# A change to a kernel

A Trainium2 kernel in Tile. Each change is traced through the code before it is run; then its result is given, and at the end why.

## The inputs

From the reference program:

~~~python
kernel_name = 'mk_gnn_resnorm_d1_gnn_r8_859a8e'
_drawn_inputs = setup_inputs
def setup_inputs(seed: int=0):
    np.random.seed(seed)
    _w = jnp.asarray
    def _rec_inputs():
        import jax
        import jax.numpy as jnp
        _gk = jax.random.key(seed)
        x = -0.0003713 + 1 * jax.random.normal(jax.random.fold_in(_gk, 1), (12500, 128), jnp.float32)
        src = jax.random.randint(jax.random.fold_in(_gk, 2), (200000,), 0, 12500, jnp.int32)
        dst = jax.random.randint(jax.random.fold_in(_gk, 3), (200000,), 0, 12500, jnp.int32)
        _o = jnp.argsort(dst, stable=True)
        src = src[_o]
        dst = dst[_o]
        edge_type_8 = jax.random.randint(jax.random.fold_in(_gk, 12), (200000,), 0, 8, jnp.int32)
        return (x, src, dst, edge_type_8)
    x, src, dst, edge_type_8 = _rec_inputs()
    def _L0_gnn_setup():
        import jax, jax.numpy as jnp
        import numpy as np
        N_NODES = 12500
        N_EDGES = 200000
        HIDDEN = 128
        N_REL = 8
        N_BASES = 8
        N_LAYERS = 2
        def _rgcn_conv(x, src, dst, et, basis, comp, root, bias):
            W = jnp.einsum('rb,bio->rio', comp, basis)
            xw = jnp.einsum('ni,rio->nro', x, W)
            msgs = xw[src, et]
            seg = dst * N_REL + et
            summed = jax.ops.segment_sum(msgs, seg, num_segments=N_NODES * N_REL)
            cnt = jax.ops.segment_sum(jnp.ones((msgs.shape[0],), x.dtype), seg, num_segments=N_NODES * N_REL)
            mean = summed / jnp.maximum(cnt, 1.0)[:, None]
            agg = mean.reshape(N_NODES, N_REL, HIDDEN).sum(axis=1)
            return agg + x @ root + bias
        key = jax.random.key(seed)
        ks = jax.random.split(key, 8)
        x = jax.random.normal(ks[0], (N_NODES, HIDDEN), dtype=jnp.float32)
        edge_index = jax.random.randint(ks[1], (2, N_EDGES), 0, N_NODES, dtype=jnp.int64)
        edge_type = jax.random.randint(ks[2], (N_EDGES,), 0, N_REL, dtype=jnp.int64)
        s = 1.0 / np.sqrt(HIDDEN)
        basis = jax.random.normal(ks[3], (N_LAYERS, N_BASES, HIDDEN, HIDDEN), dtype=jnp.float32) * s
        comp = jax.random.normal(ks[4], (N_LAYERS, N_REL, N_BASES), dtype=jnp.float32) * (1.0 / np.sqrt(N_BASES))
        root = jax.random.normal(ks[5], (N_LAYERS, HIDDEN, HIDDEN), dtype=jnp.float32) * s
        bias = jnp.zeros((N_LAYERS, HIDDEN), dtype=jnp.float32)
        return {'x': x, 'edge_index': edge_index, 'edge_type': edge_type, 'basis': basis, 'comp': comp, 'root': root, 'bias': bias}
    _L0_gnn_all = _L0_gnn_setup()
    _L0_gnn_in = {k: v for k, v in _L0_gnn_all.items() if k in ('basis', 'comp', 'root', 'bias')}
    del _L0_gnn_all
    return {'x': x, 'src': src, 'dst': dst, 'edge_type_8': edge_type_8, 'L0_gnn_basis': _L0_gnn_in['basis'], 'L0_gnn_comp': _L0_gnn_in['comp'], 'L0_gnn_root': _L0_gnn_in['root'], 'L0_gnn_bias': _L0_gnn_in['bias']}
def setup_inputs(seed=0):
    import zlib
    import numpy as np
    out = dict(_drawn_inputs(seed))
    spreads = {'L0_gnn_bias': (0.0, 0.1)}
    factors = {}
    for name, (base, spread) in spreads.items():
        noise = np.random.default_rng([zlib.crc32(name.encode()), seed]).standard_normal(out[name].shape)
        drawn = base * np.exp(spread * noise) if base else spread * noise
        out[name] = jnp.asarray(drawn.astype(out[name].dtype))
    for name, factor in factors.items():
        out[name] = (out[name] * factor).astype(out[name].dtype)
    return out
~~~

## The kernel

This version passes the check below. Parts that the changes do not touch are left out, as marked.

~~~python
from contextlib import ExitStack
import concourse.bass as bass
import concourse.tile as tile
from concourse import mybir
from concourse.masks import make_identity
from concourse._compat import with_exitstack
F32 = mybir.dt.float32
F16 = mybir.dt.float16
I32 = mybir.dt.int32
BF16 = mybir.dt.bfloat16
AF = mybir.ActivationFunctionType
ALU = mybir.AluOpType
AX = mybir.AxisListType
PSUM = bass.MemoryType.PSUM
DRAM = bass.MemoryType.DRAM
P_MAX = 128
@with_exitstack
def general_path(
    ctx: ExitStack,
    tc: tile.TileContext,
    x: bass.AP,
    src: bass.AP,
# ... lines 23 to 29 left out
):
    nc = tc.nc
    P = 128
    N, D = x.shape
    E = src.shape[0]
    L, NB = basis.shape[0], basis.shape[1]
    R = comp.shape[1]
    NT = (N + P - 1) // P
    G = 4
    NACC = 2
    T = -(-E // (P * G)) * G
    NG = T // G
    FULL = E // T
    TAIL = E - FULL * T
    ROWS = NT * P * R
    SPARE = N * R + R
    assert SPARE + P <= ROWS and D == P and FULL == P - 1 and R * NT <= 1024
    const = ctx.enter_context(tc.tile_pool(name="g_const", bufs=1))
    dram = ctx.enter_context(tc.tile_pool(name="g_dram", bufs=1, space=DRAM))
    src_i = const.tile([P, T], I32, name="src_i")
    key_f = const.tile([P, T], F32, name="key_f")
    lo_h = const.tile([P, T], F16, name="lo_h")
    hk_f = const.tile([P, T], F32, name="hk_f")
    pad0 = 96
    with tc.tile_pool(name="g_edges", bufs=1) as ep:
        dst_i = ep.tile([P, T], I32, name="dst_i")
        et_i = ep.tile([P, T], I32, name="et_i")
        for dst_t, a, fill in ((src_i, src, 0), (dst_i, dst, N), (et_i, et, 0)):
            nc.vector.memset(dst_t[pad0:P, TAIL:], fill)
            for p0, p1 in ((0, 112), (112, FULL)):
                nc.sync.dma_start(dst_t[p0:p1, :], a[p0 * T:p1 * T].rearrange("(p t) -> p t", t=T))
            nc.sync.dma_start(dst_t[FULL:P, :TAIL], a[FULL * T:E].rearrange("(p t) -> p t", p=1))
        ia = ep.tile([P, T], I32, name="ia")
        fa = ep.tile([P, T], F32, name="fa")
        etf = ep.tile([P, T], F32, name="etf")
# ... lines 65 to 69 left out
        ib = ep.tile([P, T], I32, name="ib")
        fb = ep.tile([P, T], F32, name="fb")
# ... lines 72 to 74 left out
    ident = const.tile([P, P], F32, name="ident")
    make_identity(nc, ident)
    jmp = const.tile([P, P], I32, name="jmp")
    nc.gpsimd.iota(jmp, pattern=[[1, P]], base=0, channel_multiplier=-1)
    earlier = const.tile([P, P], F32, name="earlier")
    nc.vector.tensor_scalar(earlier, jmp, 0.0, None, op0=ALU.is_lt)
    lo_io = const.tile([P, P], F16, name="lo_io")
    nc.gpsimd.iota(lo_io, pattern=[[1, P]], base=0, channel_multiplier=0,
                   allow_small_or_imprecise_dtypes=True)
    hk_io = const.tile([P, NT * R], F16, name="hk_io")
    nc.gpsimd.iota(hk_io, pattern=[[1, NT * R]], base=0, channel_multiplier=0,
                   allow_small_or_imprecise_dtypes=True)
    spare = const.tile([P, 1], F32, name="spare")
    nc.gpsimd.iota(spare, pattern=[[0, 1]], base=SPARE, channel_multiplier=1,
                   allow_small_or_imprecise_dtypes=True)
    eps = const.tile([P, 1], F32, name="eps")
    nc.vector.memset(eps, 1e-5)
    FREE = ROWS * D // P
    ZC = FREE // 14
    accs = [[dram.tile([ROWS, D], F32, name=f"acc{l}_{i}") for i in range(NACC)] for l in range(L)]
    h1_d = dram.tile([N, D], F32, name="h1_d")
    def zero(l, zeros):
        for c in range(FREE // ZC):
            for i in range(NACC):
                flat = accs[l][i].rearrange("(p k) f -> p (k f)", p=P)
                nc.sync.dma_start(flat[:, c * ZC:(c + 1) * ZC], zeros)
    w_sb = const.tile([P, L, R + 1, D], F32, name="w_sb")
    bias_sb = const.tile([P, L, D], F32, name="bias_sb")
    x_sb = const.tile([P, NT, D], F32, name="x_sb")
    h1_sb = const.tile([P, NT, D], F32, name="h1_sb")
    inv = const.tile([P, NT * R], F32, name="inv")
    idx = const.tile([P, T], I32, name="idx")
    def weights():
        with tc.tile_pool(name="g_wload", bufs=1) as wp:
            comp_sb = wp.tile([P, L * R * NB], F32, name="comp_sb")
# ... lines 110 to 113 left out
            for l in range(L):
                b_sb = wp.tile([P, NB, D], F32, name="b_sb")
# ... lines 116 to 125 left out
        NF = N // P
# ... lines 127 to 131 left out
    def edges(l, table, cnt):
        AHEAD = 3
        with ExitStack() as es:
            gp = es.enter_context(tc.tile_pool(name=f"g_gp{l}", bufs=AHEAD + 2))
            wk = es.enter_context(tc.tile_pool(name=f"g_wk{l}", bufs=2))
            pk_p = es.enter_context(tc.tile_pool(name=f"g_pk{l}", bufs=3, space=PSUM))
            pa_p = es.enter_context(tc.tile_pool(name=f"g_pa{l}", bufs=3, space=PSUM))
            rows = {}
            def gather(g):
                rows[g] = gp.tile([P, G, D], F32, name="rows")
                for j in range(G):
                    t = g * G + j
                    nc.gpsimd.indirect_dma_start(
                        out=rows[g][:, j, :], out_offset=None, in_=table,
                        in_offset=bass.IndirectOffsetOnAxis(ap=src_i[:, t:t + 1], axis=0))
            for g in range(min(AHEAD, NG)):
                gather(g)
            for g in range(NG):
                ts = slice(g * G, (g + 1) * G)
                pk = pk_p.tile([P, G, P], F32, name="pk")
# ... lines 152 to 154 left out
                same = wk.tile([P, G, P], F32, name="same", bufs=3)
                nc.vector.tensor_tensor(same, pk, key_f[:, ts].unsqueeze(2).to_broadcast([P, G, P]),
                                        op=ALU.is_equal)
                if l == 0:
                    dup = wk.tile([P, G, P], F32, name="dup")
                    nc.vector.tensor_tensor(dup, same, earlier[:, None, :].to_broadcast([P, G, P]),
                                            op=ALU.mult)
                    n_dup = wk.tile([P, G], F32, name="n_dup")
                    nc.vector.tensor_reduce(n_dup, dup, axis=AX.X, op=ALU.max)
                    off = wk.tile([P, G], F32, name="off")
# ... lines 165 to 167 left out
                    lo1 = wk.tile([P, G, P], F16, name="lo1")
# ... lines 169 to 171 left out
                    hk1 = wk.tile([P, G, NT * R], F16, name="hk1")
# ... lines 173 to 182 left out
                pa = pa_p.tile([P, G, D], F32, name="pa")
                for j in range(G):
                    nc.tensor.matmul(pa[:, j, :], same[:, j, :], xg[:, j, :], start=True, stop=True)
                sums = gp.tile([P, G, D], F32, name="sums")
# ... lines 187 to 189 left out
                for j in range(G):
                    t = g * G + j
                    nc.gpsimd.indirect_dma_start(
                        out=accs[l][t % NACC],
                        out_offset=bass.IndirectOffsetOnAxis(ap=idx[:, t:t + 1], axis=0),
                        in_=sums[:, j, :], in_offset=None, compute_op=ALU.add)
    def nodes(l, h_sb):
        last = l == L - 1
        with ExitStack() as es:
            sp = es.enter_context(tc.tile_pool(name=f"g_sp{l}", bufs=2))
            wk = es.enter_context(tc.tile_pool(name=f"g_nw{l}", bufs=2))
            pt_p = es.enter_context(tc.tile_pool(name=f"g_pt{l}", bufs=2, space=PSUM))
            po_p = es.enter_context(tc.tile_pool(name=f"g_po{l}", bufs=2, space=PSUM))
            for nt in range(NT):
# ... lines 204 to 206 left out
                for i in range(NACC):
                    si = sp.tile([P, R * D], F32, name=f"s{i}")
# ... lines 209 to 211 left out
                diag = wk.tile([P, R, P], F32, name="diag")
# ... lines 213 to 215 left out
                mT = wk.tile([P, R + 1, P], F32, name="mT")
                for r0 in range(0, R + 1, 4):
                    r1 = min(r0 + 4, R + 1)
                    pt = pt_p.tile([P, 4, P], F32, name=f"pt{r0}", bufs=2)
# ... lines 220 to 227 left out
                po = po_p.tile([P, D], F32, name="po")
                for r in range(R + 1):
                    nc.tensor.matmul(po[:n], mT[:, r, :n], w_sb[:, l, r, :], start=(r == 0), stop=(r == R))
                y = wk.tile([P, D], F32, name="y")
                nc.vector.tensor_add(y[:n], po[:n], bias_sb[:n, l, :])
                h_new = wk.tile([P, D], F32, name="h_new") if last else h1_sb[:, nt, :]
# ... lines 234 to 238 left out
                v = wk.tile([P, D], F32, name="v")
                nc.vector.tensor_add(v[:n], h_new[:n], x_sb[:n, nt, :])
                st = wk.tile([P, nc.vector.BN_STATS_DIM], F32, name="st")
                nc.vector.bn_stats(st[:n], v[:n])
                mv = wk.tile([P, nc.vector.BN_AGGR_DIM], F32, name="mv")
                nc.vector.bn_aggr(mv[:n], st[:n])
                rs = wk.tile([P, 1], F32, name="rs")
                nc.scalar.activation(rs[:n], mv[:n, 1:2], AF.Sqrt, bias=eps[:n])
                nc.vector.reciprocal(rs[:n], rs[:n])
                o = wk.tile([P, D], F32, name="o")
                nc.vector.tensor_scalar(o[:n], v[:n], mv[:n, 0:1], rs[:n], op0=ALU.subtract, op1=ALU.mult)
                nc.scalar.dma_start(out[n0:n0 + n, :], o[:n])
    with tc.tile_pool(name="g_cntp", bufs=1, space=PSUM) as cp:
        cnt = cp.tile([P, 2, 512], F32, name="cnt")
        with tc.tile_pool(name="g_zp", bufs=1) as zp:
            zeros = zp.tile([P, ZC], F32, name="zeros")
# ... lines 255 to 266 left out
class Plan:
    def __init__(self, tc, lanes):
        nc = tc.nc
        self.engines = {"PE": nc.tensor, "ACT": nc.scalar, "DVE": nc.vector, "POOL": nc.gpsimd, "SP": nc.sync}
        self.sems = {e: tc.alloc_semaphore(f"s_{e}") for e in self.engines}
        self.lanes = {}
        for kind, n in lanes.items():
            for i in range(n):
                self.sems[kind, i] = tc.alloc_semaphore(f"s_{kind}{i}")
# ... lines 276 to 282 left out
    def mark(self, eng):
        self.signals[eng].add(self.count[eng])
# ... lines 285 to 287 left out
        def need(d, op):
            proc, at = self.ops[op][0:2]
            d[proc] = max(d.get(proc, 0), at)
# ... lines 291 to 360 left out
    def landed(self, stores):
        for p in self.last:
            if (p[0] in ("hw", "aq")) == stores:
                self.engines["SP"].wait_ge(self.sems[p], self.count[p])
class Ring:
    def __init__(self, pool, n, shape, dtype, name):
        self.name, self.at = name, 0
        self.tiles = n if pool is None else [pool.tile(shape, dtype, name=f"{name}{i}") for i in range(n)]
    def take(self):
        i = self.at
        self.at = (i + 1) % len(self.tiles)
        return self.tiles[i], (self.name, i)
# ... lines 373 to 386 left out
):
    nc = tc.nc
    P = 128
    N, D = x.shape
    E = src.shape[0]
    L, NB = basis.shape[0], basis.shape[1]
    R = comp.shape[1]
    NT = (N + P - 1) // P
    K = P // R
    T = -(-E // P)
    LAST = E - (T - 1) * P
    B = -(-T // P)
    BF = T // P
    TL = T - BF * P
    Q = 8
    NQ = -(-T // Q)
    G = 8
    NG = -(-T // G)
    GB = P // G
    HALO = 48
    C = P + 2 * HALO
    W = P + HALO
    S4 = 4
    AHEAD = 5
    CLOSE = 2
    LATE = 6
    H = R // 2
    S = 8
    GN = P * S
    NX = -(-N // GN)
    HA = 24
    FIRST = 10
    TABLE = 50
    SOLO = 50
    FLAG = 100
    SOON = 16
    LAG = 3
    DONE = NT - 4
    FULL = NQ - 4
    assert D == P and R * K == P and B == BF + 1 and 1 < TL and LAST < P and BF % 4 == 0 and Q == G and N % 2 == 0
    assert FULL == NQ - 4
    main = slice(HALO, HALO + P)
    const = ctx.enter_context(tc.tile_pool(name="const", bufs=1))
    dram = ctx.enter_context(tc.tile_pool(name="dram", bufs=1, space=DRAM))
    psum = ctx.enter_context(tc.tile_pool(name="psum", bufs=1, space=PSUM))
    def keep(shape, dtype, name):
        return const.tile(shape, dtype, name=name)
    y_d = dram.tile([N * R, D], F32, name="y_d")
    w_d = dram.tile([L, R * D, D], F32, name="w_d")
    idx = keep([P, B * P], I32, "idx")
    idy = keep([P, B * P], I32, "idy")
    kr = keep([P, B * P], F32, "kr")
    w = keep([P, B * P], F32, "w")
    near = keep([P, B * P], F32, "near")
    pos = keep([P, B, 2 * R], F32, "pos")
    w_sb = keep([P, L, R + 1, D], F32, "w_sb")
    bias_t = keep([P, L], F32, "bias_t")
    eps = keep([P, 1], F32, "eps")
    ones = keep([P, 1], F32, "ones")
    ident = keep([P, P], F32, "ident")
    id_h = keep([P, P], F16, "id_h")
    jmp = keep([P, P], I32, "jmp")
    iota_f = keep([P, 2 * P], F32, "iota_f")
    part = keep([P, 1], I32, "part")
    over = {}
    at = HA * P
    def early(n, dtype, name, cells):
        nonlocal at
        over[name] = (at, at + n, cells)
        at += n
        return lambda arena: arena[:, over[name][0]:over[name][1]].bitcast(dtype)
    eq_f = [early(S4 * 4 * C // 2, F16, f"eq{i}", [("eq", i, s) for s in range(S4)]) for i in range(2)]
    low_f = early(4 * C, I32, "low", ["low"])
    key_f = early(4 * C // 2, F16, "key", ["key"])
    b_f = early(L * NB * D, F32, "b_sb", [("b_sb", l) for l in range(L)])
    src_f = early(B * P, I32, "src_i", [("src", b) for b in range(B)] + [("src", BF, 1), ("pad", "src")])
    tu_f = [early(4 * P, F32, f"tu{i}", [("tu", i)] + [("tu", i, b) for b in range(4)]) for i in range(3)]
    dx_f = early(B * C, I32, "dx", [("dx", b) for b in range(B)] + [("dx", 0, n) for n in (1, 2, 3)]
                 + [("dx", BF, 1), ("pad", "dx")])
    ex_f = early(B * C, I32, "ex", [("ex", b) for b in range(B)] + [("ex", 0, n) for n in (1, 2, 3)]
                 + [("ex", BF, 1), ("pad", "ex")])
    arena = keep([P, max(at, NT * P)], F32, "arena")
    hT = arena[:, :NT * P]
    dx, ex = (f(arena).rearrange("p (b c) -> p b c", b=B) for f in (dx_f, ex_f))
    src_i = src_f(arena).rearrange("p (b c) -> p b c", b=B)
    b_sb = b_f(arena).rearrange("p (l c) -> p l c", l=L)
    key = key_f(arena).rearrange("p (b c) -> p b c", b=4)
    low = low_f(arena).rearrange("p (b c) -> p b c", b=4)
    turns = Ring(None, [f(arena).rearrange("p (b c) -> p b c", b=4) for f in tu_f], None, None, "tu")
    eqs = Ring(None, [f(arena).rearrange("p (s b c) -> p s b c", s=S4, b=4) for f in eq_f], None, None, "eq")
    def h_cells(j):
        return [("h", j)] + [c for a, b, cells in over.values() if a < (j + 1) * P and b > j * P for c in cells]
    comp_sb = keep([P, L * R * NB], F32, "comp_sb")
    first = keep([P, B], F32, "first")
    mine = keep([P, GB], F32, "mine")
    base = keep([P, B, GB // 2, 2], F32, "base")
    small = {n: keep([P, 1], t, n) for n, t in (
        ("nb_i", I32), ("nb_n", F32), ("p_in", I32), ("p_inf", F32), ("p_g", I32), ("p_gf", F32),
        ("p_r", I32), ("p_rf", F32), ("p_b", I32), ("p_bf", F32))}
    pick = keep([P, NB + K], F32, "pick")
    mix = keep([P, L * R], F32, "mix")
    mixer = keep([P, L * R, K], F32, "mixer")
    sel = keep([P, G, K], F32, "sel")
    spread = keep([P, B, GB], F32, "spread")
    rows_r = Ring(const, AHEAD + 2, [P, Q, D], F32, "rows")
    dm_t = keep([P, 2, Q * 2 * P], F32, "dm")
    sT_r = Ring(const, 2, [P, R, G, K], F32, "sT")
    pl_r = Ring(const, 3, [P, 2 * P], F32, "pl")
    ys_r = Ring(const, 4, [P, D], F32, "ys")
    carry_r = Ring(const, 2, [P, P], F32, "carry")
    id_k = keep([P, P], F32, "id_k")
    id_r = keep([P, P], F32, "id_r")
    nfirst = keep([P, B], F32, "nfirst")
    yr_r = Ring(const, 2, [P, R, D], F32, "y_row")
    xg_r = Ring(const, 2, [P, S, D], F32, "x_g")
    wide_r = Ring(const, 2, [P, GN], F32, "wide")
    st_r = Ring(const, 2, [P, S, nc.vector.BN_STATS_DIM + nc.vector.BN_AGGR_DIM + 1], F32, "st")
    bank = psum.tile([P, 4 * P], I32, name="cols")
    cols = bank[:, :P].bitcast(F16)
    key_p = bank[:, P:P + 2 * W].bitcast(F16).rearrange("p (b c) -> p b c", b=4)
    s_b = [(psum.tile([P, 4, P], F32, name=f"s{i}"), ("ps", i)) for i in range(2)]
    y_full = (psum.tile([P, 4, P], F32, name="y"), ("py", 0))
    y_b = [(y_full[0][:, 0, :], y_full[1])]
    po_b = [(psum.tile([P, 4, P], F32, name=f"po{i}"), ("po", i)) for i in range(2)]
    pt_b = (psum.tile([P, 4, P], F32, name="pt"), ("pt", 0))
    ct_b = (psum.tile([P, 4, P], F32, name="ct"), ("ct", 0))
    y_b.append((ct_b[0][:, 0, :], ct_b[1]))
    fails = keep([P, B + 4], F32, "fails")
    fix = keep([P, 3], F32, "fix")
    fix_i = keep([P, 1], I32, "fix_i")
    real = keep([P, B], F32, "real")
    part_f = keep([P, 1], F32, "part_f")
    span = keep([P, B], F32, "span")
    lsp = keep([P, 2], F32, "lsp")
    off = keep([P, B], F32, "off")
    o2 = keep([P, B], F32, "o2")
    nb_f = keep([1, 1], F32, "nb_f")
    plan = Plan(tc, {"hw": 8, "aq": 4, "gq": 4})
    plan.seen, plan.last = {}, {}
    def vec(emit, reads=(), writes=()):
        plan.add("DVE", emit, reads, writes)
    def act(emit, reads=(), writes=()):
        plan.add("ACT", emit, reads, writes)
    def pe(emit, reads=(), writes=()):
        plan.add("PE", emit, reads, writes)
    def pool(emit, reads=(), writes=()):
        plan.add("POOL", emit, reads, writes)
    def load(out_t, in_t, reads=(), writes=(), q="SP"):
        e = nc.sync if q == "SP" else nc.scalar
        plan.add(q, lambda: e.dma_start(out_t, in_t), reads, writes, lane="hw" if q == "SP" else "aq")
    def copy(out_t, in_t, reads, writes):
        act(lambda: nc.scalar.activation(out_t, in_t, AF.Copy), reads, writes)
    def vcopy(out_t, in_t, reads, writes):
        vec(lambda: nc.vector.tensor_copy(out_t, in_t), reads, writes)
    def in_turn(emits):
        def emit():
            for e in emits:
                last = e()
            return last
        return emit
    rows_g = {}
    def floats(t, n):
        return t[:, n * P:(n + 1) * P]
    mixer_f = mixer.rearrange("p m k -> p (m k)")
    fix_rows, fix_dm = jmp.bitcast(F32), mixer_f
    fix_rows_c, fix_dm_c = ["jmp"], ["mixer"]
    y_done = [("y_d", j) for j in range(NT - 2)] + [("y_d", j, k) for j in (NT - 2, NT - 1) for k in (0, 1)]
    def gather(l, q):
        if q >= NQ:
            return
        t, cell = rows_r.take()
        rows_g[l, q] = (t, cell)
        ids = idx if l == 0 else idy
        b = q * Q // P
        reads = [("idy" if l else "idx", b)]
        if l == 0 and q == 0:
            reads = [("idx0", 0), ("idx0", Q // 2)]
        if l == 1 and q == 0:
            reads += y_done[:DONE]
        if l == 1 and q == SOON // Q:
            reads += y_done + ["fix_i"]
        table_t = x if l == 0 else y_d[:DONE * P * R, :] if q < SOON // Q else y_d
        fixes = l == 1 and q == SOON // Q
        def some(i0, i1):
            def emit():
                ins = []
                if fixes:
                    ins.append(nc.gpsimd.indirect_dma_start(
                        out=fix_rows, out_offset=None, in_=y_d,
                        in_offset=bass.IndirectOffsetOnAxis(ap=fix_i[:, 0:1], axis=0)))
                for i in range(i0, i1):
                    ins.append(nc.gpsimd.indirect_dma_start(
                        out=t[:, i - q * Q, :], out_offset=None, in_=table_t,
                        in_offset=bass.IndirectOffsetOnAxis(ap=ids[:, i:i + 1], axis=0)))
                return ins
            return emit
        i0, n = q * Q, in_quad(q)
        after = [("done", l)] if q >= NQ - LATE else []
        if q == NQ - 2:
            for h in range(2):
                plan.add("POOL", some(i0 + h * 4, i0 + h * 4 + 4), reads, [cell + (h,)], lane="gq", n=4, after=after)
        elif l == 1 and q == NQ - 1:
            for i in range(n):
                plan.add("POOL", some(i0 + i, i0 + i + 1), reads, [cell + (i,)], lane="gq", n=1, after=after)
        else:
            plan.add("POOL", some(i0, i0 + n), reads,
                     [cell + (0,), cell + (1,)] + (fix_rows_c if fixes else []), lane="gq",
                     n=n + fixes, after=after)
    def gathers(l, o):
        if o + AHEAD < NQ - LATE:
            gather(l, o + AHEAD)
        elif NQ - LATE <= o + CLOSE < NQ:
            gather(l, o + CLOSE)
        return o + CLOSE == NQ - 1
    def mixers():
        for op, val, a, f in ((ALU.logical_shift_right, 4, "p_b", "p_bf"), (ALU.bitwise_and, K - 1, "p_r", "p_rf")):
            vec(lambda op=op, val=val, a=a: nc.vector.tensor_single_scalar(small[a], part, val, op=op), ["part"], [a])
            vec(lambda a=a, f=f: nc.vector.tensor_copy(small[f], small[a]), [a], [f])
        vec(lambda: nc.vector.tensor_scalar(pick[:, :NB], iota_f[:, :NB], small["p_bf"], None, op0=ALU.is_equal),
            ["iota", "p_bf"], ["pick0"])
        vec(lambda: nc.vector.tensor_scalar(pick[:, NB:NB + K], iota_f[:, :K], small["p_rf"], None, op0=ALU.is_equal),
            ["iota", "p_rf"], ["pick1"])
        c3 = comp_sb.rearrange("p (m b) -> p m b", b=NB)
        vec(lambda: nc.vector.tensor_tensor(c3, c3, pick[:, None, :NB].to_broadcast([P, L * R, NB]), op=ALU.mult),
            ["pick0"], ["comp"])
        vec(lambda: nc.vector.tensor_reduce(mix, c3, axis=AX.X, op=ALU.add), ["comp"], ["mix"])
        vec(lambda: nc.vector.tensor_tensor(mixer, mix.unsqueeze(2).to_broadcast([P, L * R, K]),
                                            pick[:, None, NB:NB + K].to_broadcast([P, L * R, K]), op=ALU.mult),
            ["mix", "pick1"], ["mixer"])
    def weights(l, banks):
        o, oc = yr_r.tiles[l], ("y_row", l)
        of = o.rearrange("p r d -> p (r d)")
        for h in range(2):
            b, bc = banks[h]
            pe(lambda b=b, h=h: nc.tensor.matmul(b.rearrange("p t d -> p (t d)"),
                                                 mixer[:, l * R:(l + 1) * R, :].rearrange("p r k -> p (r k)"),
                                                 b_sb[:, l, h * 4 * P:(h + 1) * 4 * P], start=True, stop=True),
               ["mixer", ("b_sb", l)], [bc])
            copy(of[:, h * 4 * P:(h + 1) * 4 * P], b.rearrange("p t d -> p (t d)"), [bc], [oc + (h,)])
        load(w_d[l].rearrange("(p i) o -> p (i o)", i=R), of, [oc + (0,), oc + (1,)], [("w_d", l)])
        load(w_sb[:, l, :R, :], w_d[l].rearrange("(r i) o -> i r o", r=R), [("w_d", l)], [("w", l, r) for r in range(R)])
    def rows(a, t0, n, c0, c1):
        return bass.AP(tensor=a.tensor, offset=a.offset + t0 * P + c0, ap=[[P, n], [1, c1 - c0]])
    def blocks(a, b0, b1, c0, c1):
        return bass.AP(tensor=a.tensor, offset=a.offset + b0 * P * P + c0,
                       ap=[[P, P], [P * P, b1 - b0], [1, c1 - c0]])
    groups = [(0, 1)] + [(b, min(b + 4, B)) for b in range(1, B, 4)]
    def load_ends(b0, b1):
        for q, a, t, nm in (("ACT", dst, dx, "dx"), ("SP", et, ex, "ex")):
            load(t[:, b0:min(b1, BF), :], blocks(a, b0, min(b1, BF), -HALO, P + HALO), [],
                 [(nm, b) for b in range(b0, min(b1, BF))], q)
            if b1 == B:
                load(t[:TL - 1, BF, :], rows(a, BF * P, TL - 1, -HALO, P + HALO), [("pad", nm)], [(nm, BF)], q)
                load(t[TL - 1:TL, BF, :HALO + LAST], rows(a, T - 1, 1, -HALO, LAST), [("pad", nm)],
                     [(nm, BF, 1)], q)
    def ends(nm, b0, b1):
        return [(nm, b) for b in range(b0, b1)] + ([(nm, BF, 1)] if b1 == B else [])
    def start():
        for q, t in (("SP", 0), ("ACT", Q // 2)):
            load(idx[:, t:t + Q // 2], bass.AP(tensor=src.tensor, offset=src.offset + t * P,
                                               ap=[[1, P], [P, Q // 2], [1, 1]]), [], [("idx0", t)], q)
        load(src_i[:, 0, :], rows(src, 0, P, 0, P), [], [("src", 0)], "ACT")
        pool(lambda: nc.gpsimd.iota(jmp, pattern=[[1, P]], base=0, channel_multiplier=-1), [], ["jmp"])
        pool(lambda: nc.gpsimd.iota(part, pattern=[[0, 1]], base=0, channel_multiplier=1), [], ["part"])
        pool(lambda: nc.gpsimd.iota(iota_f, pattern=[[1, 2 * P]], base=0, channel_multiplier=0,
                                    allow_small_or_imprecise_dtypes=True), [], ["iota"])
        pool(lambda: nc.gpsimd.iota(dx[:, BF, :], pattern=[[1, C]], base=N - (TL - 1) * P - HALO - LAST,
                                    channel_multiplier=P), [], [("pad", "dx")])
        vec(lambda: nc.vector.memset(dx[0:1, 0, :HALO], -1), [], [("dx", 0)])
        vec(lambda: nc.vector.memset(ex[0:1, 0, :HALO], R), [], [("ex", 0)])
        vec(lambda: nc.vector.memset(src_i[:, BF, :], 0), [], [("pad", "src")])
        vec(lambda: nc.vector.memset(ex[:, BF, :], R), [], [("pad", "ex")])
        vec(lambda: nc.vector.tensor_scalar(ident, jmp, 0.0, None, op0=ALU.is_equal), ["jmp"], ["ident"])
        for q, a, t, nm in (("ACT", dst, dx, "dx"), ("SP", et, ex, "ex")):
            load(t[0:1, 0, HALO:], rows(a, 0, 1, 0, P + HALO), [], [(nm, 0, 1)], q)
            load(t[1:113, 0, :], rows(a, 1, 112, -HALO, P + HALO), [], [(nm, 0, 2)], q)
            load(t[113:P, 0, :], rows(a, 113, P - 113, -HALO, P + HALO), [], [(nm, 0, 3)], q)
        load(src_i[:, 1:BF, :], blocks(src, 1, BF, 0, P), [], [("src", b) for b in range(1, BF)])
        load(src_i[:TL - 1, BF, :], rows(src, BF * P, TL - 1, 0, P), [("pad", "src")], [("src", BF)])
        load(src_i[TL - 1:TL, BF, :LAST], rows(src, T - 1, 1, 0, LAST), [("pad", "src")], [("src", BF, 1)])
        load(comp_sb, bass.AP(tensor=comp.tensor, offset=comp.offset, ap=[[0, P], [1, L * R * NB]]), [],
             ["comp"], "ACT")
        load(b_sb[:, 0], basis[0].rearrange("b (h i) o -> (b h) (i o)", i=R), [], [("b_sb", 0)])
        load_ends(*groups[1])
        for l in range(L):
            load(w_sb[:, l, R, :], root[l], [], [("w", l, R)], "ACT")
        for l in range(L):
            load(bias_t[:, l:l + 1], bass.AP(tensor=bias.tensor, offset=bias.offset + l * D, ap=[[1, P], [1, 1]]), [],
                 [("bias_t", l)], "ACT")
        load(b_sb[:, 1], basis[1].rearrange("b (h i) o -> (b h) (i o)", i=R), [], [("b_sb", 1)])
        for g in groups[2:]:
            load_ends(*g)
    def turned(by, dst_t, name, src_t, src_c, b0, b1, skip=0):
        pt, pc = pt_b
        nb = b1 - b0
        def emit():
            for b in range(nb):
                last = nc.tensor.transpose(pt[:, b, :], src_t[:, b, :], ident)
            return last
        pe(emit, [src_c, "ident"], [pc])
        o = dst_t[:, b0 * P + skip:b1 * P]
        i = pt[:, :nb, :].rearrange("p b t -> p (b t)")[:, skip:]
        cells = [(name, b) for b in range(b0, b1)]
        if by == "ACT":
            copy(o, i, [pc], cells)
# ... lines 692 to 696 left out
        def emit():
            for b in range(nb):
                for i, (t, _, m, _) in enumerate(parts):
                    last = nc.tensor.matmul(pt[:, b, :], t[:, b, :], m, start=(i == 0), stop=(i == len(parts) - 1))
            return last
# ... lines 702 to 709 left out
    def sources(b0, b1):
        t, c = turns.take()
        vec(lambda: nc.vector.tensor_copy(t[:, :b1 - b0, :], src_i[:, b0:b1, :]), ends("src", b0, b1), [c])
        turned("DVE", idx, "idx", t, c, b0, b1, Q if b0 == 0 else 0)
# ... lines 714 to 742 left out
            def emit(ss=ss, eq=eq, s0=s0):
                for s in ss:
                    nc.tensor.matmul(ct[:, :nb, :], id_h, eq[:, s - s0, :nb, main], start=(s == 1), stop=False)
                    last = nc.tensor.matmul(ct[:, :nb, :], id_h, eq[:, s - s0, :nb, HALO - s:HALO + P - s],
                                            start=False, stop=(s == HALO - 1))
                return last
# ... lines 749 to 779 left out
        def emit():
            for b in range(nb):
                last = nc.tensor.transpose(pt[:, b, :], nr[:, b, :], ident)
            return last
# ... lines 784 to 886 left out
        def count():
            for j in range(SOON):
                nc.tensor.matmul(pt[:, 0, j:SOON], every, f[:, :SOON - j], start=(j == 0), stop=False)
            return nc.tensor.matmul(pt[:, 0, :SOON], after_me, f, start=False, stop=True)
# ... lines 891 to 905 left out
            def collect(half=half, hots=hots):
                for i in range(Q):
                    last = nc.tensor.matmul(pt[:, 0, :3], hots[i // 4][0][:, i % 4, :], vals[:, half * Q + i, :],
                                            start=(i == 0), stop=(i == Q - 1))
                return last
# ... lines 911 to 921 left out
    def check_all():
        pt, pc = pt_b
        pb = pt.rearrange("p b t -> p (b t)")
        pe(lambda: nc.tensor.matmul(pb[0:1, :B + 4], ones, fails, start=True, stop=True),
           ["ones"] + [("fails", b) for b in range(B + 4)], [pc])
        vec(lambda: nc.vector.tensor_reduce(nb_f, pb[0:1, :B + 4], axis=AX.X, op=ALU.max), [pc], ["nb_f"])
        vec(lambda: nc.vector.tensor_copy(bad, nb_f), ["nb_f"], ["bad"])
    def rows_of(j):
        return min(P, N - j * P)
    def tiles_of(g):
        return min(G, T - g * G)
    def in_quad(q):
        return min(Q, T - q * Q)
    dms, sT, ys, pl, ym = {}, {}, {}, {}, {}
    acc, carry, vs, xs, xT, wide = {}, {}, {}, {}, {}, {}
    def slot_hots(q):
        t, c = dms2[q] = dm2_r.take()
        i0 = q * Q
        vec(in_turn([lambda i=i: nc.vector.tensor_scalar(
            t[:, i, :], cols[:, :2 * K], kr[:, i0 + i:i0 + i + 1], w[:, i0 + i:i0 + i + 1], op0=ALU.is_equal,
            op1=ALU.mult) for i in range(Q)]),
            ["cols", "rel", ("wt", q * Q // P)], new(c))
    def slot_place(q):
        o, oc = pl[q] = pl2_r.take()
        vec(lambda: nc.vector.tensor_scalar(o, cols, pos[:, q // (2 * R), q % (2 * R):q % (2 * R) + 1], None,
                                            op0=ALU.is_equal),
            ["cols", "pos"], new(oc))
    def onehot(l, q, g=None):
        if l == 1:
            for p in range(q - LAG, FULL if q == FULL + 1 else q - LAG + 1):
                if 0 <= p < FULL and p not in pl:
                    slot_place(p)
            plan.mark("DVE")
        if l == 1 and q < FULL:
            slot_hots(q)
            plan.mark("DVE")
# ... lines 958 to 995 left out
    def shape_of(n):
        m = min(GN, N - n * GN)
        return (P, S) if m == GN else (m // 2, 2)
    def in_rows(a, n):
        p, k = shape_of(n)
        return a[n * GN:n * GN + p * k, :].rearrange("(p s) d -> p (s d)", s=k)
    ends_at = [(j, rows_of(j)) for j in range((NX - 1) * S, NT)]
    assert len(ends_at) == 2
    def load_x(n):
        if n >= NX:
            return
        p, k = shape_of(n)
        t, c = xs[n] = xg_r.take()
        if n == NX - 1:
            for s, (j, p) in enumerate(ends_at):
                load(t[:p, s, :], x[j * P:j * P + p, :], [], [c])
            return
        load(t[:p, :k, :].rearrange("p s d -> p (s d)"), in_rows(x, n), [], [c])
    def by_slot(t, n):
        p, k = shape_of(n)
        return t[:, :p * k].rearrange("f (p s) -> f s p", s=k)
# ... lines 1017 to 1020 left out
        def first_step():
            t, c = xs[n]
            if h == 0:
                xT[n] = wide_r.take()
            def emit():
                for s in range(m):
                    r = ends_at[s][1] if n == NX - 1 else p
                    last = nc.tensor.transpose(pt[:, s, :r], t[:r, 4 * h + s, :], ident[:r, :r])
                return last
            pe(emit, [c, "ident"], [pc])
        def second_step(copy=copy):
            o, oc = xT[n]
            if n == NX - 1:
                for s, (_, r) in enumerate(ends_at):
                    copy(o[:, s * P:s * P + r], pt[:, s, :r], [pc], [oc + (s,)])
                return
            copy(by_slot(o, n)[:, 4 * h:4 * h + m, :], pt[:, :m, :p], [pc], [oc + (h,)])
        return first_step, second_step
    def x_cols(j):
        n = rows_of(j)
        o, oc = xT[j * P // GN]
        return o[:, j * P % GN:j * P % GN + n], [oc + (0,), oc + (1,)]
    def two_blocks(g):
        return (g + 1) // 2 - 1
# ... lines 1045 to 1048 left out
        def some(i0, i1):
            def emit():
                for i in range(i0, i1):
                    last = nc.tensor.matmul(s_b[i // 4][0][:, i % 4, :], t[:, i, :],
                                            d[:, i, :], start=True, stop=True)
                return last
            return emit
# ... lines 1056 to 1061 left out
    def take_means(o, half=None):
        n = in_quad(o)
        if o not in sT:
            sT[o] = sT_r.take()
        t, c = sT[o]
        for h in range(-(-n // 4)) if half is None else (half,):
            m = min(4, n - 4 * h)
            s, sc = s_b[h]
            copy(t[:, :, 4 * h:4 * h + m, :].rearrange("p r t k -> p t r k"),
                 s[:, :m, :].rearrange("p t (r k) -> p t r k", k=K), [sc], [c + (h,)])
    def product(g):
        nt = tiles_of(g)
        m = nt * K
        t, c = sT.pop(g)
        y, yc = ym[g] = y_b[0]
        def emit():
            for r in range(R):
                last = nc.tensor.matmul(y[:m], t[:, r, :nt, :].rearrange("p t k -> p (t k)"), w_sb[:, 0, r, :],
                                        start=(r == 0), stop=(r == R - 1))
            return last
        pe(emit, [c + (0,), c + (1,)] + [("w", 0, r) for r in range(R)], [yc])
    def take_product(g):
        m = tiles_of(g) * K
        y, yc = ym.pop(g)
        o, oc = ys[g] = ys_r.take()
        copy(o[:m], y[:m], [yc], [oc])
# ... lines 1088 to 1103 left out
        def emit():
            ins = nc.tensor.matmul(a, o[:m], t[:m], start=opens, stop=last and not root_in)
            if root_in:
                ins = nc.tensor.matmul(a[:, :rows_of(k)], w_sb[:, 0, R, :], xt, start=False, stop=last)
            return ins
# ... lines 1109 to 1145 left out
        def carry_step():
            if k + 1 < NT:
                a, ac = acc[k]
                nt, ncell = carry[k + 1] = carry_r.take()
                vec(lambda: nc.vector.tensor_scalar(nt, a[:, P:], bias_t[:, l:l + 1], None, op0=ALU.add),
                    [ac, ("bias_t", l)], [ncell])
# ... lines 1152 to 1158 left out
            def first_step():
                pe(lambda: nc.tensor.matmul(hb[:n].rearrange("p r d -> p (r d)"), hT[:, j * P:j * P + n],
                                            w_sb[:, 1, k * H:(k + 1) * H, :].rearrange("p r d -> p (r d)"),
                                            start=True, stop=True),
                   [("h", j)] + [("w", 1, r) for r in range(k * H, (k + 1) * H)], [bc])
            def second_step(copy=copy):
                if split and k == 1:
                    vec(lambda: nc.vector.tensor_copy(yr[:n, H:, :], hb[:n]), [bc], [yrc + (k,)])
                else:
                    copy(yr[:n, k * H:(k + 1) * H, :], hb[:n], [bc], [yrc + (k,)])
                if split:
                    load(y_d[j * P * R:(j * P + n) * R, :].rearrange("(p r) d -> p r d", r=R)[:, k * H:(k + 1) * H, :],
                         yr[:n, k * H:(k + 1) * H, :], [yrc + (k,)], [("y_d", j, k)])
                elif k == 1:
                    stores.append(lambda: load(
                        y_d[j * P * R:(j * P + n) * R, :].rearrange("(p r) d -> p (r d)", r=R),
                        yr[:n].rearrange("p r d -> p (r d)"), [yrc + (0,), yrc + (1,)], [("y_d", j)], "ACT"))
# ... lines 1176 to 1192 left out
    def home(where, n, *cell):
        a = taken[where]
        taken[where] += n
        assert taken[where] <= homes[where].shape[1], where
        old[cell] = homes_c[where]
        return homes[where][:, a:a + n], cell
# ... lines 1199 to 1212 left out
    def new(cell):
        if cell in touched:
            return [cell]
        touched.add(cell)
        return [cell] + old[cell]
    hb = {}
    def open_block(k):
        n = rows_of(k)
        t, c = hb_b[k % 4]
        copy(t[:, :n], hT[:, k * P:k * P + n], [("h", k)], new(c))
        plan.mark("ACT")
        hb[k] = t, c
    def slot_numbers():
        ki = idx
        cells = [("kr", b) for b in range(B)]
        ic = homes_c["idx"]
        vec(lambda: nc.vector.tensor_copy(ki, kr), cells, ic)
        vec(lambda: nc.vector.tensor_single_scalar(ki, ki, K - 1, op=ALU.bitwise_and), [], ic)
        vec(lambda: nc.vector.tensor_copy(kr, ki), ic, cells + ["rel"])
        odd = kr.rearrange("p (t b) -> p t b", b=2)[:, :, 1]
        vec(lambda: nc.vector.tensor_scalar(odd, odd, float(K), None, op0=ALU.add), cells, ["rel"])
        plan.mark("DVE")
# ... lines 1235 to 1238 left out
        def emit():
            for i in range(Q):
                last = nc.tensor.matmul(m0[i // 2 * 2 * K:(i // 2 + 1) * 2 * K, :], d[:, i, :], t[:, i, :],
                                        start=i % 2 == 0, stop=i % 2 == 1)
            return last
# ... lines 1244 to 1263 left out
        def emit():
            ins = nc.tensor.matmul(a, o[:m], t[:m], start=opens, stop=last and not root_in and not fixed)
            if fixed:
                ins = nc.tensor.matmul(a, fix_rows, fix_dm, start=False, stop=last and not root_in)
            if root_in:
                ins = nc.tensor.matmul(a[:, :rows_of(k)], w_sb[:, 1, R, :], ht[:, :rows_of(k)], start=False, stop=last)
            return ins
# ... lines 1271 to 1282 left out
        def some(i0, i1):
            def emit():
                for i in range(i0, i1):
                    ins = nc.tensor.matmul(a, t[:, i, :], d[:, i, :],
                                           start=(opens and i == 0), stop=(last and i == n - 1))
                    if i == 0 and root_in:
                        nc.tensor.matmul(a[:, :rows_of(k)], w_sb[:, 1, R, :], ht, start=False, stop=False)
                return ins
            return emit
# ... lines 1292 to 1308 left out
    def first_sums():
        xt, xc = xs[NX - 1]
        for i, ((_, p), (b, bc)) in enumerate(zip(ends_at, po_b)):
            pe(lambda i=i, p=p, b=b: nc.tensor.matmul(b[:p, 0, :], ident[:p, :p], xt[:p, i, :], start=True, stop=False),
               [xc, "ident"], [bc])
        k = NT - 1
        a, ac = acc[k] = acc_b[k % 2]
        m = rows_of(k)
        ht, hc = hb[k]
        pe(lambda: nc.tensor.matmul(a[:, :m], w_sb[:, 1, R, :], ht[:, :m], start=True, stop=False),
           [hc, ("w", 1, R)], [ac])
    def last_norm(i):
# ... lines 1321 to 1326 left out
        A, M = nc.vector.BN_STATS_DIM, nc.vector.BN_AGGR_DIM
        t = st[:p, i, :]
        def turn():
            pe(lambda: nc.tensor.matmul(y, vt[:, i * P:i * P + p], ident, start=False, stop=True),
               [vc + (j,), "ident"], [bc])
        def stats():
            vec(lambda: nc.vector.bn_stats(t[:, :A], y), [bc], [sc + (i, 0)])
            vec(lambda: nc.vector.bn_aggr(t[:, A:A + M], t[:, :A]), [sc + (i, 0)], [sc + (i, 1)])
            act(lambda: nc.scalar.activation(t[:, A + M:], t[:, A + 1:A + 2], AF.Sqrt, bias=eps[:p]),
                [sc + (i, 1), "eps"], [sc + (i, 2)])
        def one_by():
            vec(lambda: nc.vector.reciprocal(t[:, A + M:], t[:, A + M:]), [sc + (i, 2)], [sc + (i, 3)])
        def scale():
            vec(lambda: nc.vector.tensor_scalar(z, y, t[:, A:A + 1], t[:, A + M:], op0=ALU.subtract, op1=ALU.mult),
                [sc + (i, 1), sc + (i, 3), bc, xc], [xc + (i,)])
            load(out[j * P:j * P + p, :], z, [xc + (i,)], [("out", NX - 1, i)], ("SP", "ACT")[i])
        return turn, stats, one_by, scale
    def norm(n):
# ... lines 1345 to 1348 left out
        A, M = nc.vector.BN_STATS_DIM, nc.vector.BN_AGGR_DIM
        z = xt[:p]
        halves = [(h, min(4, k - 4 * h)) for h in range(-(-k // 4))]
        def turn(h, m):
            b, bc = po_b[h]
            def emit():
                for s in range(m):
                    last = nc.tensor.transpose(b[:p, s, :], by_slot(vt, n)[:, 4 * h + s, :], ident)
                return last
            pe(emit, [vc + (j,) for j in range(n * S, min(n * S + S, NT))] + ["ident"], [bc])
            plan.mark("PE")
        def add(h, m):
            b, bc = po_b[h]
            zh = z[:, 4 * h:4 * h + m, :]
            vec(lambda: nc.vector.tensor_add(zh, b[:p, :m, :], zh), [bc, xc], [xc + (0,)])
            plan.mark("DVE")
        def each(f):
            return in_turn([lambda s=s: f(s) for s in range(k)])
        def stats():
            vec(each(lambda s: nc.vector.bn_stats(st[:p, s, :A], z[:, s, :])), [xc + (0,)], [sc + (0,)])
        def aggr():
            vec(each(lambda s: nc.vector.bn_aggr(st[:p, s, A:A + M], st[:p, s, :A])), [sc + (0,)], [sc + (1,)])
        def root_of():
            act(lambda: nc.scalar.activation(st[:p, :k, A + M], st[:p, :k, A + 1], AF.Sqrt, bias=eps[:p]),
                [sc + (1,), "eps"], [sc + (2,)])
        def one_by():
            vec(lambda: nc.vector.reciprocal(st[:p, :k, A + M], st[:p, :k, A + M]), [sc + (2,)], [sc + (3,)])
        def scale():
            vec(each(lambda s: nc.vector.tensor_scalar(z[:, s, :], z[:, s, :], st[:p, s, A:A + 1], st[:p, s, A + M:],
                                                       op0=ALU.subtract, op1=ALU.mult)),
                [sc + (1,), sc + (3,)], [xc + (0,)])
        def store():
            cut = p // 16 * 16
            for q, p0, p1 in (("SP", 0, cut), ("ACT", cut, p)):
                if p1 > p0:
                    load(in_rows(out, n)[p0:p1], xt[p0:p1, :k, :].rearrange("p s d -> p (s d)"), [xc + (0,)],
                         [("out", n, q)] + ([xc] if p0 == 0 else []), q)
# ... lines 1386 to 1389 left out
    def sup(q):
        return (q * Q + G) // (2 * G) - 1
    def load_flag():
        engines = {"PE": mybir.EngineType.PE, "ACT": mybir.EngineType.Activation, "DVE": mybir.EngineType.DVE,
                   "POOL": mybir.EngineType.Pool, "SP": mybir.EngineType.SP}
        def emit():
            _, (plan.redo,) = nc.values_load_multi_w_load_instructions(
                bad, engines=list(engines.values()), min_val=0, max_val=P_MAX)
        for e in engines:
            plan.add(e, emit if e == "SP" else lambda: None, ["bad"])
    def run(gen, n):
        for _ in range(n):
            if next(gen, gen) is gen:
                return True
        return False
# ... lines 1405 to 1432 left out
    def prep():
        for i in range(1, len(groups)):
            if i + 1 < len(groups):
                sources(*groups[i + 1])
                yield
            yield from counts(i)
    parts = prep()
    def checks():
        weights(1, (pt_b, pt_b))
        yield
        for b in range(B):
            yield from check_edges(b)
        yield from check_span()
        yield from check_place()
        yield from fix_list()
# ... lines 1448 to 1463 left out
    def end():
        for k, step in ending:
            step()
            if k >= 0:
                tables.extend(table(k))
        ending.clear()
    def close(k):
        if k is not None:
            a, b = finish(0, k)
            opened.append(a)
            ending.append((k, b))
# ... lines 1475 to 1529 left out
    def table_now():
        a, b = tables.pop(0)(pt_b)
        a()
        b()
        batch(None)
    def placed(o):
        close(place(o))
        for step in opened:
            step()
        opened.clear()
        end()
# ... lines 1541 to 1592 left out
    def opened_by(q):
        return q == 0 or sup(q - 1) != sup(q), q == NQ - 1 or sup(q + 1) != sup(q)
    def opening(p):
        if 2 <= p < NQ and sup(p) != sup(p - 1):
            open_block(sup(p))
    def closed(j):
        if j >= 0 and opened_by(j)[1]:
            a, b = finish(1, sup(j))
            a()
            plan.mark("DVE")
            ending.append((sup(j), b))
    def ended():
        for j, step in ending:
            step()
            plan.mark("DVE")
            n = j // S
            if j >= 0 and j % S == S - 1:
                norm(n)
                if n + 2 < NX:
                    todo.extend([lambda: None] * 2 + [lambda n=n: load_x(n + 2)])
        ending.clear()
    for q in range(NQ):
        near_end = q >= FULL
        if q == FLAG:
            load_flag()
        plan.lazy = not near_end
        k = sup(q)
        if gathers(1, q):
            pool(lambda: nc.gpsimd.drain())
        opens, last = opened_by(q)
        if opens and q >= FULL:
            acc[k] = acc_b[k % 2]
        if q == NQ - 1:
# ... lines 1626 to 1642 left out
        late = q - LAG
        if q < FULL:
            slot_sums(q)
            if late >= 0:
                place_sums(late, sup(late), *opened_by(late))
        if q == FULL:
            closed(late - 1)
            for p in range(late, FULL):
                place_sums(p, sup(p), *opened_by(p))
                closed(p)
                ended()
        if q >= FULL:
            add_rows(q, k, opens, last)
        onehot(1, q + 2)
        if q < FULL - 1:
            opening(late + 2)
        elif q >= FULL:
            opening(q + 2)
        if todo:
            todo.pop(0)()
        for i in range(2):
# ... lines 1664 to 1671 left out
            if not near_end:
                break
        if q == FULL - 1:
            for p in range(late + 2, FULL + 2):
                opening(p)
        while near_end and todo:
# ... lines 1678 to 1680 left out
def kernel_body(
    ctx: ExitStack,
    tc: tile.TileContext,
    x: bass.AP,
    src: bass.AP,
    dst: bass.AP,
    et: bass.AP,
    basis: bass.AP,
    comp: bass.AP,
    root: bass.AP,
    bias: bass.AP,
    out: bass.AP,
):
    nc = tc.nc
    flag = ctx.enter_context(tc.tile_pool(name="flag", bufs=1))
    bad = flag.tile([1, 1], I32, name="bad")
    plan = ordered_path(tc, bad, x, src, dst, et, basis, comp, root, bias, out)
    every = [mybir.EngineType.PE, mybir.EngineType.Activation, mybir.EngineType.DVE, mybir.EngineType.Pool,
             mybir.EngineType.SP]
    tc.mark_branch_hint_location("redo", "LikelyTaken", every)
    with tc.tile_critical(sync_engine=mybir.EngineType.Pool):
        plan.emit()
    with tc.If(plan.redo > 0, label="redo"):
        with tc.tile_critical():
            plan.landed(True)
        general_path(tc, x, src, dst, et, basis, comp, root, bias, out)
    with tc.tile_critical():
        plan.landed(True)
_INS = ["x", "src", "dst", "edge_type_8", "L0_gnn_basis", "L0_gnn_comp", "L0_gnn_root", "L0_gnn_bias"]
_OUTS = [((12500, 128), "float32")]
def kernel(**inputs):
    import numpy as _np
    import concourse.bacc as _bacc
    import concourse.tile as _tile
    from concourse import mybir as _mybir
    from concourse.bass_utils import run_bass_kernel_spmd as _run
    nc = _bacc.Bacc("TRN2", target_bir_lowering=False, num_devices=1)
    arrays, args = {}, []
    for name in _INS:
        a = _np.ascontiguousarray(inputs[name])
        arrays[f"in_{name}_dram"] = a
        args.append(nc.dram_tensor(f"in_{name}_dram", a.shape, _mybir.dt.from_np(a.dtype), kind="ExternalInput").ap())
    for i, (shape, dtype) in enumerate(_OUTS):
        dt = _mybir.dt.from_np(_np.dtype(dtype))
        args.append(nc.dram_tensor(f"out_{i}_dram", shape, dt, kind="ExternalOutput").ap())
    with _tile.TileContext(nc) as tc:
# ... lines 1727 to 1731 left out
~~~

## The check

Each version is built for the chip and then run in the instruction-level simulator with its race detector on. The run must end, and the outputs must be finite and agree with the reference within bounds. A version can fail by a data race, a semaphore race, a deadlock, NaN or inf, wrong values, a read of memory that it has not written, or a refusal by the build. The simulator fills memory that was never written with NaN and refuses most reads of bytes that still belong to an earlier tile. Tile gives a tile its slot at its first write; tiles of one tag take their slots in the order in which the code first writes them, while other ready work may be reordered; a deadlock over slots is found when the kernel is built.

## Change 1, to the kernel above

~~~diff
--- before.py
+++ after.py
@@ -545,6 +545,13 @@
             return last
         return emit
     rows_g = {}
+    blank = keep([P, P], F32, "blank").bitcast(mybir.dt.uint8)
+    paused, pauses = tc.alloc_semaphore("s_pause"), [0]
+    def pause(n):
+        if pauses[0]:
+            nc.gpsimd.wait_ge(paused, pauses[0])
+        nc.gpsimd.memset(blank[:, :n], 0).then_inc(paused, 1)
+        pauses[0] += 1
     def floats(t, n):
         return t[:, n * P:(n + 1) * P]
     mixer_f = mixer.rearrange("p m k -> p (m k)")
@@ -578,6 +585,12 @@
                     ins.append(nc.gpsimd.indirect_dma_start(
                         out=t[:, i - q * Q, :], out_offset=None, in_=table_t,
                         in_offset=bass.IndirectOffsetOnAxis(ap=ids[:, i:i + 1], axis=0)))
+                    n = (0, P, 2 * P, 4 * P, 0, 0)[q // 32] if q < FULL else 0
+                    if n:
+                        pause(n)
+                if q // 32 == 4:
+                    pause(4 * P)
+                    pause(4 * P)
                 return ins
             return emit
         i0, n = q * Q, in_quad(q)
~~~

### Trace

1. The diff, hunk by hunk.
 - Hunk 1 adds `blank = keep([P, P], F32, "blank").bitcast(mybir.dt.uint8)`: a new tile in pool `const` (bufs=1), 128 × 4 = 512 bytes per partition, viewed as 512 uint8 columns.
 - It adds the semaphore `s_pause`, the counter `pauses`, and `pause(n)`: a Pool wait, then a Pool `memset` of `blank[:, :n]` that increments `paused` by 1.
 - Hunk 2, in the emitter of `gather`: after each indirect DMA it sets `n` from a table indexed by `q // 32` and calls `pause(n)`. After the loop, for `q // 32 == 4`, it makes two calls of `pause(4 * P)`.

2. Names and indices. T = -(-200000 // 128) = 1563, NQ = 196, FULL = 192. For q = 0 the index is 0 and n = 0. For q = 32 it is 1 and n = 128. For q = 100 it is 3 and n = 512. For q = 191 it is 5 and n = 0. Does q = 195 index entry 6 of a six-entry tuple? The conditional `if q < FULL else 0` guards the whole subscript, so it is not evaluated. The new `n` is local to `emit`, assigned before it is read there. The outer `n = in_quad(q)` handed to `plan.add` is a different variable and is unchanged.

3. The list that `emit` returns. `ins` still holds only the DMAs, eight for an ordinary q, matching `n=n + fixes` in `plan.add`. At l = 1, q = 2 the fix gather makes nine, also as before, and no pause runs there because q // 32 = 0. The attachment of lane increments is in left-out lines of `Plan.add` and `Plan.emit`, and they receive the same list.

4. Semaphore values. First call: `pauses[0]` is 0, no wait, memset, +1. Second call: `wait_ge(paused, 1)`, memset, +1. Call k waits for k − 1, which only the k − 1 earlier memsets can supply. Per layer there are 32 × 8 × 3 = 768 calls plus 32 × 2 = 64, so 832; over both layers 1664. No printed line clears or otherwise increments `paused`. Could Pool wait for ever? Each wait names an increment of an earlier Pool instruction that nothing later holds back. No hang arises from it.

5. Is there a write-after-write race on `blank`? Successive memsets cover overlapping columns on the same engine. The Trainium skill's GPSIMD Engine Reference says consecutive Pool instructions are no barrier between the Q7 cores, while a wait on the completion semaphore orders them. `nc.gpsimd.wait_ge(paused, pauses[0])` is exactly that wait. No other printed line names `blank`, so no stale read exists.

6. Legality of the operand. GpSimd writes SBUF, never PSUM, and `memset` is one of its operations. One-byte elements may start anywhere. The bitcast follows the form of `bank[:, :P].bitcast(F16)`, which widens the last dim; by 4 here, 128 floats become 512 bytes. `4 * P` = 512 therefore stays within the tile, with no column over.

7. Does the tile fit? The code reuses `jmp.bitcast(F32)` and `mixer_f` for the fix rows instead of taking new tiles, which suggests that SBUF is scarce. The sum, in bytes per partition:
 - `arena`: 24·128 = 3072 floats, eq 2·1792 = 3584, low 896, key 448, b_sb 2048, src 1664, tu 1536, dx 2912, ex 2912. That makes 19072 floats, above NT·P = 12544, so 76288 bytes.
 - `idx`, `idy`, `kr`, `w`, `near`: 5 · 6656 = 33280. Running 109568.
 - `pos` 832, `w_sb` 9216: 119616.
 - `ident` 512, `id_h` 256, `jmp` 512, `iota_f` 1024: 121920.
 - `comp_sb` 512, `base` 832, `mixer` 1024, `sel` 512, `spread` 832: 125632.
 - `rows` 7 · 4096 = 28672: 154304. `dm` 16384: 170688.
 - `sT` 8192, `pl` 3072, `ys` 2048, `carry` 1024: 185024.
 - `id_k`, `id_r` 1024: 186048.
 - `y_row` 8192, `x_g` 8192, `wide` 8192: 210624. `st` with 6 + 2 + 1 columns: 2 · 288 = 576, giving 211200.

8. The small tiles, each rounded up to 32 bytes per partition, the unit in which SBUF tiles are padded: `bias_t`, `eps`, `ones`, `part` 128; `first` 64; `mine` 64; ten in `small` 320; `pick` 96; `mix` 64; `nfirst` 64; `fails` 96; `fix` 32; `fix_i` 32; `real` 64; `part_f` 32; `span` 64; `lsp` 32; `off` 64; `o2` 64; `nb_f` 32; and `bad` in pool `flag` 32. Together 1344, so 212544 before the change.

9. The limit. The Trainium skill's page "SBUF — State Buffer" gives 224 KiB active per partition less 16 KiB of DMA-descriptor scratch: 208 KiB = 212992 bytes. The passing kernel leaves 448 bytes, consistent with its passing. `blank` needs 512, and 212544 + 512 = 213056, which is 64 bytes over. Could the unpadded figures save it? Without rounding the small tiles take 696 bytes and the total would be 212408, which fits. The stated padding decides against that reading. Any further `keep` in left-out lines would only worsen the total.

10. Can `blank` share a slot? `keep` passes `name=name` into a pool with bufs=1, so the new name "blank" has its own slot beside the others, and all of these tiles serve the one plan. Nothing printed overlays it on `arena`, unlike the `early` tiles.

11. Weighing. The semaphore chain, indices and operand hold up. The memsets write zeros that nobody reads, so values are unchanged. The one finding is space: 64 bytes too many in a pool that the printed sizes nearly fill. It would be met while the kernel is built, before any instruction runs. The remaining doubt is the narrow margin, since the exact reserve and padding determine it. The forecast is a refusal by the build for lack of SBUF.

Verdict before the run: the build refuses it (chance of passing: 24 in 100).

### Result

The version was refused by the build.

~~~text
ValueError: Not enough space for pool "const" with 208.03125 kb per partition, max_allocated=0 in MemoryType.SB. There was 207.8125 kb per partition left
  Pool allocated at kernel.py:429
  line 1740, in kernel: kernel_body(tc, *args)
~~~

## Trying a fix

Step 9 found it: `blank` overfills `const`. The message's 208.03125 KB is 213024 bytes for `const`, including `blank`'s 512; its 207.8125 KB left is 212800. The excess is 224, not 64. At most 288 bytes fit, so a 256-byte `blank` needs `4 * P` written in two ordered pieces.

~~~diff
--- before.py
+++ after.py
@@ -546,11 +546,12 @@
         return emit
     rows_g = {}
-    blank = keep([P, P], F32, "blank").bitcast(mybir.dt.uint8)
+    blank = keep([P, P // 2], F32, "blank").bitcast(mybir.dt.uint8)
     paused, pauses = tc.alloc_semaphore("s_pause"), [0]
     def pause(n):
-        if pauses[0]:
-            nc.gpsimd.wait_ge(paused, pauses[0])
-        nc.gpsimd.memset(blank[:, :n], 0).then_inc(paused, 1)
-        pauses[0] += 1
+        for i in range(0, n, 2 * P):
+            if pauses[0]:
+                nc.gpsimd.wait_ge(paused, pauses[0])
+            nc.gpsimd.memset(blank[:, :min(n - i, 2 * P)], 0).then_inc(paused, 1)
+            pauses[0] += 1
     def floats(t, n):
         return t[:, n * P:(n + 1) * P]
~~~

`const` falls to 212768 bytes, 32 below the 212800 left. Every pause writes as many elements as before, and each piece waits for all earlier memsets. The increments rise from 1664 to 2304 over both layers. The remaining risks are that count and a fault that the refusal hid, such as how left-out emission lines treat the extra Pool instructions; neither weighs much, since the returned DMA lists are unchanged. Chance of passing: 85 in 100.

The patched version passed the check.

The pass confirms that a 256-byte `blank` lets `const` fit and that the simulator accepts the split pauses; the patched version was not run on a chip. The patch cures the space fault and keeps every pause's element count. It gives up the single 512-column `memset`: each `pause(4 * P)` now writes the same 256 columns twice, with one more wait between. The split `memset` was run only with the smaller tile.

## Why change 1 failed

The deciding rule is that a pool must fit in the SBUF left per partition, and each tile of `const` under its own name adds its bytes, rounded up to 32. The first half comes from the refusal, the padding from the stated rule that SBUF tiles are padded. The Trainium skill's 224 − 16 = 208 KiB is only the rough limit. Before the change these lines were protected by 288 spare bytes alone.

On a chip. The build refuses this version, so no program exists and nothing reaches a chip.

The trace in hindsight. Steps 7 to 9 decided it. Step 9 is wrong on "leaves 448 bytes" and "64 bytes over": the spare was 288 and the excess is 224. Step 11 repeats the false 64. Its comparison with 212992 counts `bad` but misses a further 160 bytes that were also gone; what holds them is not printed. Its "696 bytes" unrounded omits `bad`, which step 8 lists; with it the sum is 700. The result settles the doubt over padding: the rounded tiles, with `blank` and without `bad`, give exactly the reported request. It also bears out the guessed `st` width of 6 + 2 + 1 columns and the absence of left-out `keep` calls that add to the pool. The pass of the patched version agrees with this count, by which 32 bytes remain.

To carry over. When a change adds a persistent tile to a nearly full `bufs=1` SBUF pool whose tiles each have their own name, sum every tile rounded up to 32 bytes per partition, and treat 208 KiB as an upper bound, since some bytes may already be taken.
